# A change to a kernel

A Trainium2 kernel in Tile for eight cores. Each change is traced through the code before it is run; then its result is given, and at the end why.

## The inputs

From the reference program:

~~~python
kernel_name = 'mk_seq_preln_d1_jaxref_r8_a8cc95'
~~~

The reference program's inputs, by name, type and shape, before any split over the cores:

~~~text
L0_attn_x: bfloat16 [1, 2048, 256]
L0_attn_w_qkv: bfloat16 [384, 256]
L0_attn_w_proj: bfloat16 [256, 256]
L0_attn_q_gain: bfloat16 [16]
L0_ffn_w_router: bfloat16 [256, 8]
L0_ffn_w1: bfloat16 [8, 256, 176]
L0_ffn_w2: bfloat16 [8, 176, 256]
L0_ffn_w3: bfloat16 [8, 256, 176]
L0_ffn_ws1: bfloat16 [256, 352]
L0_ffn_ws2: bfloat16 [352, 256]
L0_ffn_ws3: bfloat16 [256, 352]
~~~

## The kernel

This version passes the check below. Lines that stand in the diff are not repeated here, as marked.

~~~python
import numpy as np
import ml_dtypes
import concourse.bass as bass
import concourse.tile as tile
from concourse import mybir
F32 = mybir.dt.float32
BF16 = mybir.dt.bfloat16
F16 = mybir.dt.float16
ACT = mybir.ActivationFunctionType
ALU = mybir.AluOpType
AX = mybir.AxisListType
T, D, H, KV, HD = 2048, 256, 16, 4, 16
E, F, FS = 8, 176, 352
HID = E * F + FS
NHT = 14
RMS_EPS = 1.1920929e-07
LN_EPS = 1e-5
SHIFT = 6.0
NEG = -30000.0
def input_shard_spec():
    return {}
def _rope():
    inv = (np.float32(1.0) / np.float32(10000.0) ** (np.arange(0, HD, 2, dtype=np.float32) / np.float32(HD))).astype(np.float32)
    fr = np.outer(np.arange(T, dtype=np.float32), inv).astype(np.float32)
    c, s = np.cos(fr).astype(np.float32), np.sin(fr).astype(np.float32)
    return np.concatenate([c, c, s, -s], axis=1)
def kernel(tc, ins, outs):
    nc = tc.nc
    out = outs[0]
    x = ins["L0_attn_x"][0]
    wqkv, wproj, gain = ins["L0_attn_w_qkv"], ins["L0_attn_w_proj"], ins["L0_attn_q_gain"]
    wr, w1, w2, w3 = ins["L0_ffn_w_router"], ins["L0_ffn_w1"], ins["L0_ffn_w2"], ins["L0_ffn_w3"]
    ws1, ws2, ws3 = ins["L0_ffn_ws1"], ins["L0_ffn_ws2"], ins["L0_ffn_ws3"]
    rope = _rope()
    ktab_np = np.ascontiguousarray(rope.reshape(16, 128, 32).transpose(1, 0, 2))
    qtab_np = np.ascontiguousarray(rope.reshape(2, 128, 8, 32).transpose(2, 1, 0, 3))
    ma = np.zeros((8, 128, 128), np.float16)
# ... lines 38 to 49 stand in the diff
    sel[8, E * F:HID] = 1.0
    ktab_d = nc.inline_tensor(ktab_np, name="ktab_c")
    qtab_d = nc.inline_tensor(qtab_np, name="qtab_c")
    ma_d = nc.inline_tensor(ma, name="ma_c")
# ... lines 54 to 62 stand in the diff
        pp = st.enter_context(tc.tile_pool(name="pp", bufs=4))
        ps_s = st.enter_context(tc.tile_pool(name="ps_s", bufs=3, space=bass.MemoryType.PSUM))
# ... lines 65 to 164 stand in the diff
            mv = wk.tile([128, n, 2], F32, name=f"mv{nm}", tag=f"mv{nm}")
            for t in range(n):
                nc.vector.bn_stats(out=bs[:, t, :], in_=src[:, t, :])
                nc.vector.bn_aggr(out=mv[:, t, :], in_=bs[:, t, :])
            return mv
        def mm_u(o, xTt, cols, n0, n1):
            for k in range(2):
                nc.tensor.matmul(out=o, lhsT=xTt[:, k, cols], rhs=WT[:, k, n0:n1], start=(k == 0), stop=False)
            for k in range(2):
                nc.tensor.matmul(out=o, lhsT=xTt[:, k, cols], rhs=MU[:, n0:n1], start=False, stop=(k == 1))
        def rope_into(eng, dst, kn, tab, n, hh, nm):
            a = wk.tile([128, n, hh, 16], F32, name=f"ra{nm}", tag=f"ra{nm}")
            b = wk.tile([128, n, hh, 16], F32, name=f"rb{nm}", tag=f"rb{nm}")
# ... lines 178 to 278 stand in the diff
            for t in range(2):
                pt = ps_m.tile([128, 2, 128], BF16, name="ptp", tag="m")
# ... lines 281 to 319 stand in the diff
            nc.vector.reciprocal(out=sg[:], in_=sg[:])
            cs = wk.tile([128, 1], F32, name="cs", tag="cs")
# ... lines 322 to 333 stand in the diff
                cp = pool.tile([128, 4, 128], F32, name="cp", tag=tg)
# ... lines 335 to 384 stand in the diff
            cc.remote_dma_broadcast_einops(every[:], o_sb[:], remote_sem=recv, repeat="R p b f -> S p b R f")
            cc.wait_inc(recv, 16, acquire=[every[:]])
        ov = out[0].rearrange("(b p c) d -> p b (c d)", b=2, p=128, c=8)
        nc.sync.dma_start(out=ov, in_=every.rearrange("p b c f -> p b (c f)"))
~~~

## The check

Each version is built for the chip and then run in the instruction-level simulator with its race detector on. The run must end, and the outputs must be finite and agree with the reference within bounds. A version can fail by a data race, a semaphore race, a deadlock, NaN or inf, wrong values, a read of memory that it has not written, or a refusal by the build. The simulator fills memory that was never written with NaN and refuses most reads of bytes that still belong to an earlier tile. Tile gives a tile its slot at its first write; tiles of one tag take their slots in the order in which the code first writes them, while other ready work may be reordered; a deadlock over slots is found when the kernel is built.

## Change 1, to the kernel above

~~~diff
--- before.py
+++ after.py
@@ -38,12 +38,10 @@
     mb = np.zeros((128, 4, 16), np.float16)
     kk = np.arange(128)
     for c in range(8):
-        for h in range(4):
-            for j in range(16):
-                ma[c, 32 * h + j] = np.where(kk > 8 * j + c, NEG, 0.0)
-    for h in range(4):
         for j in range(16):
-            mb[32 * h + j, :, j] = 1.0
+            ma[c, j] = np.where(kk > 8 * j + c, NEG, 0.0)
+    for j in range(16):
+        mb[j, :, j] = 1.0
     sel = np.zeros((9, NHT * 128), ml_dtypes.bfloat16)
     for e in range(E):
         sel[e, e * F:(e + 1) * F] = 1.0
@@ -54,9 +52,10 @@
     mb_d = nc.inline_tensor(mb, name="mb_c")
     sel_d = nc.inline_tensor(sel, name="sel_c")
     idh_d = nc.inline_tensor(np.eye(128, dtype=np.float16), name="idh_c")
+    idf_d = nc.inline_tensor(np.eye(128, dtype=np.float32), name="idf_c")
     idb_d = nc.inline_tensor(np.eye(128).astype(ml_dtypes.bfloat16), name="idb_c")
-    pid = nc.sync.partition_id()
     from contextlib import ExitStack
+    ET = mybir.EngineType
     with ExitStack() as st:
         cst = st.enter_context(tc.tile_pool(name="cst", bufs=1))
         wk = st.enter_context(tc.tile_pool(name="wk", bufs=2))
@@ -65,100 +64,112 @@
         ps_m = st.enter_context(tc.tile_pool(name="ps_m", bufs=1, space=bass.MemoryType.PSUM))
         ps_y = st.enter_context(tc.tile_pool(name="ps_y", bufs=1, space=bass.MemoryType.PSUM))
         w_sb = cst.tile([128, 3, 256], BF16, name="w_sb")
-        nc.sync.dma_start(out=w_sb[:], in_=wqkv.rearrange("(t p) d -> p t d", p=128))
         xT = [cst.tile([128, 2, 512], BF16, name=f"xT{c}") for c in range(4)]
         xt = [cst.tile([128, 4, 256], BF16, name=f"xt{c}") for c in range(4)]
         x_own = cst.tile([128, 2, 256], BF16, name="x_own")
         idh = cst.tile([128, 128], F16, name="idh")
         idb = cst.tile([128, 128], BF16, name="idb")
-        nc.scalar.dma_start(out=xt[0][:], in_=x[0:512, :].rearrange("(t p) d -> p t d", p=128))
-        nc.sync.dma_start_transpose(out=xT[0][:], in_=x[0:512, :])
-        nc.gpsimd.dma_start(out=idb[:], in_=idb_d[:, :])
-        nc.gpsimd.dma_start(out=idh[:], in_=idh_d[:, :])
+        idf = cst.tile([128, 128], F32, name="idf")
+        qtab = cst.tile([128, 2, 32], F32, name="qtab")
+        ktab = cst.tile([128, 16, 32], F32, name="ktab")
+        mas = cst.tile([128, 128], F16, name="mas")
+        mbs = cst.tile([128, 4, 16], F16, name="mbs")
+        gq = cst.tile([128, 16], BF16, name="gq")
+        wp_sb = cst.tile([128, 2, 256], BF16, name="wp_sb")
+        wr_sb = cst.tile([128, 2, 8], BF16, name="wr_sb")
+        sel_sb = cst.tile([9, NHT * 128], BF16, name="sel_sb")
+        w1_sb = cst.tile([128, 2, NHT * 128], BF16, name="w1_sb")
+        w3_sb = cst.tile([128, 2, NHT * 128], BF16, name="w3_sb")
+        w2_sb = cst.tile([128, NHT, 256], BF16, name="w2_sb")
+        wv = wqkv.rearrange("(t p) d -> p t d", p=128)
         xv = x.rearrange("(b p c) d -> c p b d", b=2, p=128, c=8)
-        nc.sync.dma_start(out=x_own[:], in_=xv[bass.ds(pid, 1)].rearrange("o p b d -> (o p) b d"))
-        qtab = cst.tile([128, 2, 32], F32, name="qtab")
-        nc.sync.dma_start(out=qtab[:], in_=qtab_d[bass.ds(pid, 1)].rearrange("o p b d -> (o p) b d"))
-        mas = cst.tile([128, 128], F16, name="mas")
-        nc.sync.dma_start(out=mas[:], in_=ma_d[bass.ds(pid, 1)].rearrange("o p k -> (o p) k"))
-        ktab = cst.tile([128, 16, 32], F32, name="ktab")
-        nc.scalar.dma_start(out=ktab[:], in_=ktab_d[:, :, :])
-        gq = cst.tile([128, 16], BF16, name="gq")
-        nc.scalar.dma_start(out=gq[:], in_=gain[:].partition_broadcast(128))
-        mbs = cst.tile([128, 4, 16], F16, name="mbs")
-        nc.scalar.dma_start(out=mbs[:], in_=mb_d[:, :, :])
-        for c in range(1, 4):
-            nc.sync.dma_start_transpose(out=xT[c][:], in_=x[512 * c:512 * (c + 1), :])
-            nc.scalar.dma_start(out=xt[c][:], in_=x[512 * c:512 * (c + 1), :].rearrange("(t p) d -> p t d", p=128))
-        wp_sb = cst.tile([128, 2, 256], BF16, name="wp_sb")
-        nc.gpsimd.dma_start(out=wp_sb[:], in_=wproj.rearrange("(t p) d -> p t d", p=128))
-        wr_sb = cst.tile([128, 2, 8], BF16, name="wr_sb")
-        nc.gpsimd.dma_start(out=wr_sb[:], in_=wr.rearrange("(k p) e -> p k e", p=128))
-        sel_sb = cst.tile([9, NHT * 128], BF16, name="sel_sb")
-        nc.gpsimd.dma_start(out=sel_sb[:], in_=sel_d[:, :])
-        w1_sb = cst.tile([128, 2, HID], BF16, name="w1_sb")
-        w3_sb = cst.tile([128, 2, HID], BF16, name="w3_sb")
-        w2_sb = cst.tile([128, NHT, 256], BF16, name="w2_sb")
-        for wsb, we, wsh in ((w1_sb, w1, ws1), (w3_sb, w3, ws3)):
-            for k in range(2):
-                nc.sync.dma_start(out=wsb[:, k, 0:E * F].rearrange("p (e f) -> p e f", e=E),
-                                  in_=we[:, 128 * k:128 * (k + 1), :].rearrange("e p f -> p e f"))
-            nc.sync.dma_start(out=wsb[:, :, E * F:], in_=wsh.rearrange("(k p) f -> p k f", p=128))
-        nc.sync.dma_start(out=w2_sb[:, 0:11, :], in_=w2[:, :, :].flatten_outer_dims().rearrange("(t p) d -> p t d", p=128))
-        nc.sync.dma_start(out=w2_sb[:, 11:13, :], in_=ws2[0:256, :].rearrange("(t p) d -> p t d", p=128))
-        nc.sync.dma_start(out=w2_sb[0:96, 13, :], in_=ws2[256:352, :])
+        with tc.manual_schedule(engines={ET.SP}):
+            nc.scalar.preload_act_table_set("natural_log_exp_and_others")
+            nc.sync.dma_start(out=w_sb[:, 2, :], in_=wv[:, 2, :])
+            nc.scalar.dma_start(out=idb[:], in_=idb_d[:, :])
+            nc.sync.dma_start_transpose(out=xT[0][:], in_=x[0:512, :])
+            nc.scalar.dma_start(out=xt[0][:], in_=x[0:512, :].rearrange("(t p) d -> p t d", p=128))
+            pid = nc.sync.partition_id()
+            nc.sync.dma_start(out=w_sb[:, 0:2, :], in_=wv[:, 0:2, :])
+            nc.sync.dma_start(out=x_own[:], in_=xv[bass.ds(pid, 1)].rearrange("o p b d -> (o p) b d"))
+            nc.scalar.dma_start(out=ktab[:], in_=ktab_d[:, :, :])
+            nc.scalar.dma_start(out=idh[:], in_=idh_d[:, :])
+            nc.sync.dma_start(out=qtab[:], in_=qtab_d[bass.ds(pid, 1)].rearrange("o p b d -> (o p) b d"))
+            nc.scalar.dma_start(out=gq[:], in_=gain[:].partition_broadcast(128))
+            nc.sync.dma_start(out=mas[:], in_=ma_d[bass.ds(pid, 1)].rearrange("o p k -> (o p) k"))
+            nc.sync.dma_start_transpose(out=xT[1][:], in_=x[512:1024, :])
+            nc.sync.dma_start(out=mbs[:], in_=mb_d[:, :, :])
+            nc.sync.dma_start(out=xt[1][:], in_=x[512:1024, :].rearrange("(t p) d -> p t d", p=128))
+            nc.sync.dma_start(out=wp_sb[:], in_=wproj.rearrange("(t p) d -> p t d", p=128))
+            for c in range(2, 4):
+                nc.sync.dma_start_transpose(out=xT[c][:], in_=x[512 * c:512 * (c + 1), :])
+                nc.sync.dma_start(out=xt[c][:], in_=x[512 * c:512 * (c + 1), :].rearrange("(t p) d -> p t d", p=128))
+            nc.sync.dma_start(out=wr_sb[:], in_=wr.rearrange("(k p) e -> p k e", p=128))
+            nc.sync.dma_start(out=idf[:], in_=idf_d[:, :])
+            nc.sync.dma_start(out=sel_sb[:], in_=sel_d[:, :])
+            for wsb, we, wsh in ((w1_sb, w1, ws1), (w3_sb, w3, ws3)):
+                for k in range(2):
+                    nc.sync.dma_start(out=wsb[:, k, 0:E * F].rearrange("p (e f) -> p e f", e=E),
+                                      in_=we[:, 128 * k:128 * (k + 1), :].rearrange("e p f -> p e f"))
+                nc.sync.dma_start(out=wsb[:, :, E * F:HID], in_=wsh.rearrange("(k p) f -> p k f", p=128))
+            nc.sync.dma_start(out=w2_sb[:, 0:11, :], in_=w2[:, :, :].flatten_outer_dims().rearrange("(t p) d -> p t d", p=128))
+            nc.sync.dma_start(out=w2_sb[:, 11:13, :], in_=ws2[0:256, :].rearrange("(t p) d -> p t d", p=128))
+            nc.sync.dma_start(out=w2_sb[0:96, 13, :], in_=ws2[256:352, :])
         ones = cst.tile([128, 128], BF16, name="ones")
-        nc.vector.memset(ones[:], 1.0)
         kpad = cst.tile([128, 16, 4, 32], F16, name="kpad")
         qpad = cst.tile([128, 2, 4, 4, 32], F16, name="qpad")
         vt = cst.tile([128, 16, 4, 17], F16, name="vt")
-        nc.gpsimd.memset(kpad[:], 0.0)
-        nc.gpsimd.memset(qpad[:], 0.0)
+        QTb = cst.tile([128, 2, 4, 4, 128], F16, name="QTb")
+        lneps = cst.tile([128, 1], F32, name="lneps")
+        nc.vector.memset(ones[:], 1.0)
+        nc.vector.memset(kpad[:], 0.0)
+        nc.vector.memset(kpad[:, :, :, 16:17], 1.0)
+        nc.vector.memset(QTb[:, 0], 0.0)
+        nc.gpsimd.memset(qpad[:, 0], 0.0)
         nc.gpsimd.memset(vt[:, :, :, 16:17], 1.0)
-        nc.gpsimd.memset(kpad[:, :, :, 16:17], 1.0)
+        nc.gpsimd.memset(lneps[:], LN_EPS)
         pdiag = [cst.tile([128, 16, 128], F16, name=f"pd{i}") for i in range(8)]
         for i in range(1, 8):
             nc.gpsimd.memset(pdiag[i][:, :, 0:16 * i], 0.0)
-        lneps = cst.tile([128, 1], F32, name="lneps")
-        nc.vector.memset(lneps[:], LN_EPS)
-        def rsqrt(o, i):
-            nc.scalar.activation(out=o, in_=i, func=ACT.Ln)
+        nc.gpsimd.memset(qpad[:, 1], 0.0)
+        nc.gpsimd.memset(QTb[:, 1], 0.0)
+        nc.gpsimd.memset(w1_sb[:, :, HID:], 0.0)
+        nc.gpsimd.memset(w3_sb[:, :, HID:], 0.0)
+        nc.gpsimd.memset(w2_sb[96:128, 13, :], 0.0)
+        def rsqrt(o, i, **kw):
+            nc.scalar.activation(out=o, in_=i, func=ACT.Ln, **kw)
             nc.scalar.activation(out=o, in_=o, func=ACT.Exp, scale=-0.5)
-        def ternary(src, nt, nm):
-            sb = cst.tile([128, nt * 2], BF16, name=f"{nm}_sb")
-            sf = cst.tile([128, nt * 2], F32, name=f"{nm}_sf")
-            thr = cst.tile([128, nt * 2], F32, name=f"{nm}_thr")
-            nthr = cst.tile([128, nt * 2], F32, name=f"{nm}_nthr")
+        def ternary(eng, src, n, nm):
+            sb = cst.tile([128, n * 2], BF16, name=f"{nm}_sb")
+            sf = cst.tile([128, n * 2], F32, name=f"{nm}_sf")
+            thr = cst.tile([128, n * 2], BF16, name=f"{nm}_thr")
+            nthr = cst.tile([128, n * 2], BF16, name=f"{nm}_nthr")
             sv = src.rearrange("p t (g k) -> p (t g) k", g=2)
             nc.vector.tensor_reduce(out=sf[:], in_=sv, axis=AX.X, op=ALU.add, apply_absolute_value=True)
             nc.vector.tensor_scalar(out=sb[:], in0=sf[:], scalar1=1.0 / 128, scalar2=1e-8, op0=ALU.mult, op1=ALU.max)
-            nc.vector.tensor_copy(out=sf[:], in_=sb[:])
-            nc.vector.tensor_scalar(out=thr[:], in0=sf[:], scalar1=257.0 / 512, scalar2=None, op0=ALU.mult)
-            nc.vector.tensor_scalar(out=nthr[:], in0=sf[:], scalar1=-257.0 / 512, scalar2=None, op0=ALU.mult)
-            a = cst.tile([128, nt, 256], BF16, name=f"{nm}_a")
-            b = cst.tile([128, nt, 256], BF16, name=f"{nm}_b")
-            wt = cst.tile([128, nt, 256], BF16, name=f"{nm}_wt")
-            av, bv = a.rearrange("p t (g k) -> p (t g) k", g=2), b.rearrange("p t (g k) -> p (t g) k", g=2)
-            for t in reversed(range(nt)):
-                for g in range(2):
-                    i = t * 2 + g
-                    nc.vector.tensor_scalar(out=av[:, i, :], in0=sv[:, i, :], scalar1=thr[:, i:i + 1], scalar2=sf[:, i:i + 1], op0=ALU.is_gt, op1=ALU.mult)
-                    nc.vector.tensor_scalar(out=bv[:, i, :], in0=sv[:, i, :], scalar1=nthr[:, i:i + 1], scalar2=sf[:, i:i + 1], op0=ALU.is_lt, op1=ALU.mult)
-                nc.vector.tensor_tensor(out=wt[:, t, :], in0=a[:, t, :], in1=b[:, t, :], op=ALU.subtract)
+            nc.vector.tensor_scalar(out=thr[:], in0=sb[:], scalar1=0.5, scalar2=None, op0=ALU.mult)
+            nc.vector.tensor_scalar(out=nthr[:], in0=sb[:], scalar1=-0.5, scalar2=None, op0=ALU.mult)
+            a = cst.tile([128, n * 2, 128], BF16, name=f"{nm}_a")
+            b = cst.tile([128, n * 2, 128], BF16, name=f"{nm}_b")
+            wt = cst.tile([128, n, 256], BF16, name=f"{nm}_wt")
+            bc = lambda s: s[:, :, None].to_broadcast([128, n * 2, 128])
+            nc.vector.tensor_tensor(out=a[:], in0=sv, in1=bc(thr), op=ALU.is_gt)
+            nc.vector.tensor_tensor(out=b[:], in0=sv, in1=bc(nthr), op=ALU.is_lt)
+            eng.tensor_tensor(out=a[:], in0=a[:], in1=b[:], op=ALU.subtract)
+            eng.tensor_tensor(out=wt.rearrange("p t (g k) -> p (t g) k", g=2), in0=a[:], in1=bc(sb), op=ALU.mult)
             return wt
-        wt = ternary(w_sb[:], 3, "tq")
         WT = cst.tile([128, 2, 384], BF16, name="WT")
         MU = cst.tile([128, 384], F16, name="MU")
-        def wT_rows(t):
-            pt = ps_s.tile([128, 2, 128], BF16, name="pt", tag="s")
-            for k in range(2):
-                nc.tensor.transpose(out=pt[:, k, :], in_=wt[:, t, 128 * k:128 * (k + 1)], identity=idb[:])
-            nc.vector.tensor_copy(out=WT[:, :, 128 * t:128 * (t + 1)], in_=pt[:])
-            pm = ps_s.tile([128, 128], F32, name="pm", tag="s")
-            for k in range(2):
-                nc.tensor.matmul(out=pm[:], lhsT=ones[:], rhs=WT[:, k, 128 * t:128 * (t + 1)], start=(k == 0), stop=(k == 1))
-            nc.scalar.mul(out=MU[:, 128 * t:128 * (t + 1)], in_=pm[:], mul=-1.0 / 256)
-        wT_rows(2)
+        def wT_rows(wt, t, n):
+            for s in range(n):
+                pt = ps_s.tile([128, 2, 128], BF16, name="pt", tag="s")
+                for k in range(2):
+                    nc.tensor.transpose(out=pt[:, k, :], in_=wt[:, s, 128 * k:128 * (k + 1)], identity=idb[:])
+                nc.scalar.copy(out=WT[:, :, 128 * (t + s):128 * (t + s + 1)], in_=pt[:])
+            pm = ps_s.tile([128, 128 * n], F32, name="pm", tag="s")
+            for k in range(2):
+                nc.tensor.matmul(out=pm[:], lhsT=ones[:], rhs=WT[:, k, 128 * t:128 * (t + n)], start=(k == 0), stop=(k == 1))
+            nc.scalar.mul(out=MU[:, 128 * t:128 * (t + n)], in_=pm[:], mul=-1.0 / 256)
         KT = cst.tile([128, 16, 128], F16, name="KT")
         def stats(src, n, nm):
             bs = wk.tile([128, n, 6], F32, name=f"bs{nm}", tag=f"bs{nm}")
@@ -178,101 +189,92 @@
             cc = tab[:, :, None, 0:16].to_broadcast([128, n, hh, 16])
             s1 = tab[:, :, None, 16:24].to_broadcast([128, n, hh, 8])
             s2 = tab[:, :, None, 24:32].to_broadcast([128, n, hh, 8])
-            eng.tensor_tensor(out=a[:], in0=kn[:], in1=cc, op=ALU.mult)
+            eng.tensor_tensor(out=a[:], in0=kn, in1=cc, op=ALU.mult)
             eng.tensor_tensor(out=b[:, :, :, 0:8], in0=kn[:, :, :, 8:16], in1=s1, op=ALU.mult)
             eng.tensor_tensor(out=b[:, :, :, 8:16], in0=kn[:, :, :, 0:8], in1=s2, op=ALU.mult)
             eng.tensor_tensor(out=dst, in0=a[:], in1=b[:], op=ALU.add)
-        def kv_chunk(c):
-            eng = nc.vector if c == 0 else nc.gpsimd
+        def kv_chunk(c, pool, tg, early):
+            kv = pool.tile([128, 4, 128], F32, name="kv", tag=tg)
+            for t in range(2):
+                mm_u(kv[:, t, :], xT[c], slice(128 * t, 128 * (t + 1)), 256, 384)
+            if not early:
+                yield
+            for t in range(2, 4):
+                mm_u(kv[:, t, :], xT[c], slice(128 * t, 128 * (t + 1)), 256, 384)
             mv = stats(xt[c], 4, "k")
-            kv = ps_m.tile([128, 4, 128], F32, name="kv", tag="m")
-            for t in range(4):
-                mm_u(kv[:, t, :], xT[c], slice(128 * t, 128 * (t + 1)), 256, 384)
+            ev = wk.tile([128, 4], F32, name="ev", tag="evk")
+            arg = wk.tile([128, 4, 5], F32, name="arg", tag="argk")
+            nc.vector.tensor_scalar(out=ev[:], in0=mv[:, :, 1], scalar1=LN_EPS, scalar2=RMS_EPS, op0=ALU.add, op1=ALU.mult)
+            nc.vector.tensor_scalar(out=arg[:, :, 4], in0=mv[:, :, 1], scalar1=LN_EPS, scalar2=1.0 / 256, op0=ALU.add, op1=ALU.mult)
+            yield
+            kv4 = kv[:, :, 0:64].rearrange("p t (h d) -> p t h d", h=4)
             sq = wk.tile([128, 4, 64], F32, name="sq", tag="sqk")
             nc.scalar.activation(out=sq[:], in_=kv[:, :, 0:64], func=ACT.Square)
             ss = wk.tile([128, 4, 4], F32, name="ss", tag="ssk")
             nc.vector.tensor_reduce(out=ss[:], in_=sq.rearrange("p t (h d) -> p t h d", h=4), axis=AX.X, op=ALU.add)
-            arg = wk.tile([128, 4, 5], F32, name="arg", tag="argk")
-            ev = wk.tile([128, 4], F32, name="ev", tag="evk")
-            nc.vector.tensor_scalar(out=ev[:], in0=mv[:, :, 1], scalar1=LN_EPS, scalar2=RMS_EPS, op0=ALU.add, op1=ALU.mult)
             nc.vector.scalar_tensor_tensor(out=arg[:, :, 0:4], in0=ss[:], scalar=1.0 / 16, in1=ev[:, :, None].to_broadcast([128, 4, 4]), op0=ALU.mult, op1=ALU.add)
-            nc.vector.tensor_scalar(out=arg[:, :, 4], in0=mv[:, :, 1], scalar1=LN_EPS, scalar2=1.0 / 256, op0=ALU.add, op1=ALU.mult)
+            yield
             rs = wk.tile([128, 4, 5], F32, name="rs", tag="rsk")
             rsqrt(rs[:], arg[:])
-            kn = wk.tile([128, 4, 4, 16], F32, name="kn", tag="kn")
-            nc.vector.tensor_tensor(out=kn[:], in0=kv[:, :, 0:64].rearrange("p t (h d) -> p t h d", h=4),
-                                    in1=rs[:, :, 0:4, None].to_broadcast([128, 4, 4, 16]), op=ALU.mult)
+            kb = rs[:, :, 0:4, None].to_broadcast([128, 4, 4, 16])
+            kdst = kpad[:, 4 * c:4 * c + 4, :, 0:16]
+            if early:
+                kr = wk.tile([128, 4, 4, 16], F32, name="kr", tag="kr")
+                rope_into(nc.vector, kr[:], kv4, ktab[:, 4 * c:4 * c + 4, :], 4, 4, "k")
+                nc.vector.tensor_tensor(out=kdst, in0=kr[:], in1=kb, op=ALU.mult)
+            else:
+                kn = wk.tile([128, 4, 4, 16], F32, name="kn", tag="kn")
+                nc.vector.tensor_tensor(out=kn[:], in0=kv4, in1=kb, op=ALU.mult)
+                rope_into(nc.gpsimd, kdst, kn[:], ktab[:, 4 * c:4 * c + 4, :], 4, 4, "k")
             nc.vector.tensor_tensor(out=vt[:, 4 * c:4 * c + 4, :, 0:16], in0=kv[:, :, 64:128].rearrange("p t (h d) -> p t h d", h=4),
                                     in1=rs[:, :, 4:5, None].to_broadcast([128, 4, 4, 16]), op=ALU.mult)
-            rope_into(eng, kpad[:, 4 * c:4 * c + 4, :, 0:16], kn, ktab[:, 4 * c:4 * c + 4, :], 4, 4, "k")
-            ktp = ps_m.tile([128, 4, 128], F16, name="ktp", tag="m")
+            yield
+            if not early:
+                yield
+                yield
+            ktp = pool.tile([128, 4, 128], F16, name="ktp", tag=tg)
             for t in range(4):
                 nc.tensor.transpose(out=ktp[:, t, :], in_=kpad[:, 4 * c + t, :, :].rearrange("p h d -> p (h d)"), identity=idh[:])
-            nc.vector.tensor_copy(out=KT[:, 4 * c:4 * c + 4, :], in_=ktp[:])
-        kv_chunk(0)
-        wT_rows(0)
-        wT_rows(1)
+            (nc.scalar.copy if early else nc.vector.tensor_copy)(out=KT[:, 4 * c:4 * c + 4, :], in_=ktp[:])
         g4 = cst.tile([128, 16], F32, name="g4")
-        nc.vector.tensor_scalar(out=g4[:], in0=gq[:], scalar1=0.25, scalar2=None, op0=ALU.mult)
-        gabs = cst.tile([128, 16], F32, name="gabs")
-        nc.scalar.activation(out=gabs[:], in_=gq[:], func=ACT.Abs)
-        for b in range(2):
-            nc.vector.tensor_scalar(out=qpad[:, b, :, :, 16].rearrange("p g h -> p h g"), in0=gabs.rearrange("p (h g) -> p h g", h=4),
-                                    scalar1=-4.0, scalar2=SHIFT, op0=ALU.mult, op1=ALU.add)
-        QT = cst.tile([128, 2, 4, 128], F16, name="QT")
+        gsh = cst.tile([128, 16], F32, name="gsh")
         xoT = cst.tile([128, 2, 256], BF16, name="xoT")
-        def q_block(b):
-            po = ps_s.tile([128, 2, 128], BF16, name="po", tag="s")
+        def q_block(b, pool, tg, early):
+            po = pool.tile([128, 2, 128], BF16, name="po", tag=tg)
             for k in range(2):
                 nc.tensor.transpose(out=po[:, k, :], in_=x_own[:, b, 128 * k:128 * (k + 1)], identity=idb[:])
-            nc.vector.tensor_copy(out=xoT[:, :, 128 * b:128 * (b + 1)], in_=po[:])
+            (nc.scalar.copy if early else nc.vector.tensor_copy)(out=xoT[:, :, 128 * b:128 * (b + 1)], in_=po[:])
             mv = stats(x_own[:, b:b + 1, :], 1, "q")
-            qp = ps_s.tile([128, 256], F32, name="qp", tag="s")
+            ev = wk.tile([128, 1], F32, name="evq", tag="evq")
+            nc.vector.tensor_scalar(out=ev[:], in0=mv[:, 0, 1:2], scalar1=LN_EPS, scalar2=RMS_EPS, op0=ALU.add, op1=ALU.mult)
+            nc.vector.tensor_copy(out=qpad[:, b, :, :, 16].rearrange("p g h -> p h g"), in_=gsh.rearrange("p (h g) -> p h g", h=4))
+            yield
+            qp = pool.tile([128, 256], F32, name="qp", tag=tg)
             mm_u(qp[:], xoT, slice(128 * b, 128 * (b + 1)), 0, 256)
+            yield
             sq = wk.tile([128, 256], F32, name="sqq", tag="sqq")
             nc.scalar.activation(out=sq[:], in_=qp[:], func=ACT.Square)
             ss = wk.tile([128, 16], F32, name="ssq", tag="ssq")
             nc.vector.tensor_reduce(out=ss[:], in_=sq.rearrange("p (h d) -> p h d", h=16), axis=AX.X, op=ALU.add)
-            ev = wk.tile([128, 1], F32, name="evq", tag="evq")
-            nc.vector.tensor_scalar(out=ev[:], in0=mv[:, 0, 1:2], scalar1=LN_EPS, scalar2=RMS_EPS, op0=ALU.add, op1=ALU.mult)
             nc.vector.tensor_scalar(out=ss[:], in0=ss[:], scalar1=1.0 / 16, scalar2=ev[:], op0=ALU.mult, op1=ALU.add)
+            yield
             rsqrt(ss[:], ss[:])
             nc.vector.tensor_tensor(out=ss[:], in0=ss[:], in1=g4[:], op=ALU.mult)
-            qn = wk.tile([128, 1, 16, 16], F32, name="qn", tag="qn")
-            nc.vector.tensor_tensor(out=qn[:, 0], in0=qp.rearrange("p (h d) -> p h d", h=16), in1=ss[:, :, None].to_broadcast([128, 16, 16]), op=ALU.mult)
-            qr = wk.tile([128, 1, 16, 16], F16, name="qr", tag="qr")
-            rope_into(nc.vector, qr[:], qn, qtab[:, b:b + 1, :], 1, 16, "q")
-            nc.vector.tensor_copy(out=qpad[:, b, :, :, 0:16].rearrange("p g h d -> p h g d"), in_=qr[:, 0].rearrange("p (h g) d -> p h g d", h=4))
-            qt = ps_s.tile([128, 4, 128], F16, name="qt", tag="s")
+            qr = wk.tile([128, 1, 16, 16], F32, name="qr", tag="qr")
+            rope_into(nc.vector, qr[:], qp[:, None, :].rearrange("p o (h d) -> p o h d", h=16), qtab[:, b:b + 1, :], 1, 16, "q")
+            nc.vector.tensor_tensor(out=qpad[:, b, :, :, 0:16].rearrange("p g h d -> p h g d"), in0=qr[:, 0].rearrange("p (h g) d -> p h g d", h=4),
+                                    in1=ss.rearrange("p (h g) -> p h g", h=4)[:, :, :, None].to_broadcast([128, 4, 4, 16]), op=ALU.mult)
+            yield
+            if not early:
+                yield
+            qt = pool.tile([128, 4, 128], F16, name="qt", tag=tg)
             for g in range(4):
                 nc.tensor.transpose(out=qt[:, g, :], in_=qpad[:, b, g, :, :].rearrange("p h d -> p (h d)"), identity=idh[:])
-            nc.vector.tensor_copy(out=QT[:, b], in_=qt[:])
-        q_block(0)
-        def attn_tile(b, t, yps, first, last):
-            i = t - 8 * b
-            diag = i >= 0
-            lo = 16 * i if diag else 0
-            pt = pdiag[i] if diag else pp.tile([128, 16, 128], F16, name="pt", tag="p")
-            for hp in range(2):
-                sp = ps_s.tile([128, 2, 4, 128], F32, name="sp", tag="s")
-                for h2 in range(2):
-                    h = 2 * hp + h2
-                    nc.tensor.matmul(out=sp[:, h2, :, lo:128], lhsT=KT[32 * h:32 * h + 17, t, :], rhs=QT[32 * h:32 * h + 17, b, :, lo:128],
-                                     start=True, stop=not diag, skip_group_check=True)
-                    if diag:
-                        nc.tensor.matmul(out=sp[:, h2, :, lo:lo + 16], lhsT=mas[32 * h:32 * h + 16, :], rhs=mbs[32 * h:32 * h + 16, :, :],
-                                         start=False, stop=True, skip_group_check=True)
-                nc.scalar.activation(out=pt[:, 8 * hp:8 * hp + 8, lo:128], in_=sp[:, :, :, lo:128].rearrange("p a g q -> p (a g) q"), func=ACT.Exp)
-            for hh in range(16):
-                nc.tensor.matmul(out=yps[:, hh, :], lhsT=pt[:, hh, :], rhs=vt[:, t, hh // 4, :], start=(first and hh == 0), stop=last, skip_group_check=True)
-        def attn_norm(b, yps):
-            rden = wk.tile([128, 16], F32, name="rden", tag="rden")
-            nc.vector.reciprocal(out=rden[:], in_=yps[:, :, 16])
-            yn = wk.tile([128, 16, 16], F16, name="yn", tag="yn")
-            nc.vector.tensor_tensor(out=yn[:], in0=yps[:, :, 0:16], in1=rden[:, :, None].to_broadcast([128, 16, 16]), op=ALU.mult)
-            return yn
+            for h in range(4):
+                eng = nc.scalar.copy if early and h % 2 else nc.vector.tensor_copy
+                eng(out=QTb[32 * h:32 * h + 32, b, h], in_=qt[32 * h:32 * h + 32])
         WpT = cst.tile([128, 2, 256], BF16, name="WpT")
-        wtp = ternary(wp_sb[:], 2, "tp")
+        wrc = cst.tile([128, 2, 8], F32, name="wrc")
         x1 = cst.tile([128, 2, 256], F32, name="x1")
         o_sb = cst.tile([128, 2, 256], BF16, name="o_sb")
         def wp_prep():
@@ -281,39 +283,92 @@
                 for k in range(2):
                     nc.tensor.transpose(out=pt[:, k, :], in_=wtp[:, t, 128 * k:128 * (k + 1)], identity=idb[:])
                 nc.vector.tensor_copy(out=WpT[:, :, 128 * t:128 * (t + 1)], in_=pt[:])
-        def post(b, yn, pool, tg):
+                yield
+            pw = ps_m.tile([128, 8], F32, name="pw", tag="m")
+            for k in range(2):
+                nc.tensor.matmul(out=pw[:], lhsT=ones[:], rhs=wr_sb[:, k, :], start=(k == 0), stop=(k == 1))
+            for k in range(2):
+                nc.vector.scalar_tensor_tensor(out=wrc[:, k, :], in0=pw[:], scalar=-1.0 / 256, in1=wr_sb[:, k, :], op0=ALU.mult, op1=ALU.add)
+            yield
+        yps = [None, None]
+        sps, pts = {}, {}
+        def scores(b, t, hp):
+            i = t - 8 * b
+            diag = i >= 0
+            lo = 16 * i if diag else 0
+            sp = ps_s.tile([128, 2, 4, 128], F32, name="sp", tag="s")
+            for h2 in range(2):
+                h = 2 * hp + h2
+                nc.tensor.matmul(out=sp[:, h2, :, lo:128], lhsT=KT[:, t, :], rhs=QTb[:, b, h, :, lo:128],
+                                 start=True, stop=not diag, skip_group_check=True)
+                if diag:
+                    nc.tensor.matmul(out=sp[:, h2, :, lo:lo + 16], lhsT=mas[:], rhs=mbs[:],
+                                     start=False, stop=True, skip_group_check=True)
+            sps[b, t, hp] = sp
+        def expo(b, t, hp):
+            i = t - 8 * b
+            lo = 16 * i if i >= 0 else 0
+            if hp == 0:
+                pts[b, t] = pdiag[i] if i >= 0 else pp.tile([128, 16, 128], F16, name="pt", tag="p")
+            sp = sps.pop((b, t, hp))
+            nc.scalar.activation(out=pts[b, t][:, 8 * hp:8 * hp + 8, lo:128], in_=sp[:, :, :, lo:128].rearrange("p a g q -> p (a g) q"), func=ACT.Exp)
+        def av(b, t, hp):
+            if t == 0 and hp == 0:
+                yps[b] = ps_y.tile([128, 16, 17], F32, name=f"y{b}", tag="y")
+            for hh in range(8 * hp, 8 * hp + 8):
+                nc.tensor.matmul(out=yps[b][:, hh, :], lhsT=pts[b, t][:, hh, :], rhs=vt[:, t, hh // 4, :],
+                                 start=(t == 0 and hh == 0), stop=(t == 8 * b + 7), skip_group_check=True)
+        def attn_norm(b):
+            rden = wk.tile([128, 16], F32, name="rden", tag="rden")
+            nc.vector.reciprocal(out=rden[:], in_=yps[b][:, :, 16])
+            yn = wk.tile([128, 16, 16], F16, name="yn", tag="yn")
+            nc.vector.tensor_tensor(out=yn[:], in0=yps[b][:, :, 0:16], in1=rden[:, :, None].to_broadcast([128, 16, 16]), op=ALU.mult)
+            return yn
+        def post(b, yn, pool, tg, tail):
             junk = wk.tile([128, 256], F32, name="junk", tag="junk")
             ssy = wk.tile([128, 1], F32, name="ssy", tag="ssy")
             nc.scalar.activation(out=junk[:], in_=yn.rearrange("p h d -> p (h d)"), func=ACT.Square, accum_out=ssy[:])
             nc.vector.tensor_scalar(out=ssy[:], in0=ssy[:], scalar1=1.0 / 256, scalar2=RMS_EPS * 256, op0=ALU.mult, op1=ALU.add)
-            rsqrt(ssy[:], ssy[:])
             yt = pool.tile([128, 2, 128], F16, name="ytp", tag=tg)
             for k in range(2):
                 nc.tensor.transpose(out=yt[:, k, :], in_=yn[:, 8 * k:8 * k + 8, :].rearrange("p h d -> p (h d)"), identity=idh[:])
             yT = wk.tile([128, 2, 128], F16, name="yT", tag="yT")
             nc.vector.tensor_copy(out=yT[:], in_=yt[:])
+            yield
+            rsqrt(ssy[:], ssy[:])
             pr = pool.tile([128, 256], F32, name="pr", tag=tg)
             for k in range(2):
                 nc.tensor.matmul(out=pr[:], lhsT=yT[:, k, :], rhs=WpT[:, k, :], start=(k == 0), stop=(k == 1))
             nc.vector.scalar_tensor_tensor(out=x1[:, b, :], in0=pr[:], scalar=ssy[:], in1=x_own[:, b, :], op0=ALU.mult, op1=ALU.add)
             mv = stats(x1[:, b:b + 1, :], 1, "l")
+            yield
+            yield
+            x1p = pool.tile([128, 2, 128], F32, name="x1p", tag=tg)
+            for k in range(2):
+                nc.tensor.transpose(out=x1p[:, k, :], in_=x1[:, b, 128 * k:128 * (k + 1)], identity=idf[:])
             r2 = wk.tile([128, 1], F32, name="r2", tag="r2")
-            nc.scalar.activation(out=r2[:], in_=mv[:, 0, 1:2], func=ACT.Ln, bias=lneps[:])
-            nc.scalar.activation(out=r2[:], in_=r2[:], func=ACT.Exp, scale=-0.5)
+            rsqrt(r2[:], mv[:, 0, 1:2], bias=lneps[:])
             hl = wk.tile([128, 256], F16, name="hl", tag="hl")
             nc.vector.tensor_scalar(out=hl[:], in0=x1[:, b, :], scalar1=mv[:, 0, 0:1], scalar2=r2[:], op0=ALU.subtract, op1=ALU.mult)
+            x1T = wk.tile([128, 2, 128], F32, name="x1T", tag="x1T")
+            (nc.scalar.copy if tail else nc.vector.tensor_copy)(out=x1T[:], in_=x1p[:])
+            nr2 = wk.tile([128, 1], F32, name="nr2", tag="nr2")
+            nc.vector.tensor_scalar(out=nr2[:], in0=r2[:], scalar1=-1.0, scalar2=None, op0=ALU.mult)
+            yield
             ht = pool.tile([128, 2, 128], F16, name="htp", tag=tg)
             for k in range(2):
                 nc.tensor.transpose(out=ht[:, k, :], in_=hl[:, 128 * k:128 * (k + 1)], identity=idh[:])
             hT = wk.tile([128, 2, 128], F16, name="hT", tag="hT")
             nc.vector.tensor_copy(out=hT[:], in_=ht[:])
+            yield
             lg = pool.tile([128, 8], F32, name="lg", tag=tg)
             for k in range(2):
-                nc.tensor.matmul(out=lg[:], lhsT=hT[:, k, :], rhs=wr_sb[:, k, :], start=(k == 0), stop=(k == 1))
+                nc.tensor.matmul(out=lg[:], lhsT=x1T[:, k, :], rhs=wrc[:, k, :], start=(k == 0), stop=(k == 1))
+            yield
+            sg = wk.tile([128, 8], F32, name="sg", tag="sg")
+            nc.scalar.activation(out=sg[:], in_=lg[:], func=ACT.Exp, scale=nr2[:])
             lgs = wk.tile([128, 8], F32, name="lgs", tag="lgs")
             nc.vector.tensor_copy(out=lgs[:], in_=lg[:])
-            sg = wk.tile([128, 8], F32, name="sg", tag="sg")
-            nc.scalar.activation(out=sg[:], in_=lgs[:], func=ACT.Exp, scale=-1.0)
             mx = wk.tile([128, 8], F32, name="mx", tag="mx")
             nc.vector.max(out=mx[:], in_=lgs[:])
             nc.vector.tensor_scalar(out=sg[:], in0=sg[:], scalar1=1.0, scalar2=None, op0=ALU.add)
@@ -322,12 +377,16 @@
             nc.vector.scalar_tensor_tensor(out=sg[:], in0=lgs[:], scalar=mx[:, 1:2], in1=sg[:], op0=ALU.is_ge, op1=ALU.mult, accum_out=cs[:])
             nc.vector.reciprocal(out=cs[:], in_=cs[:])
             cb = wk.tile([128, 16], BF16, name="cb", tag="cb")
-            nc.gpsimd.memset(cb[:, 8:16], 0.5)
-            nc.vector.tensor_scalar(out=cb[:, 0:8], in0=sg[:], scalar1=cs[:], scalar2=0.5, op0=ALU.mult, op1=ALU.mult)
+            half = 1.0 if tail else 0.5
+            nc.gpsimd.memset(cb[:, 8:16], half)
+            nc.vector.tensor_scalar(out=cb[:, 0:8], in0=sg[:], scalar1=cs[:], scalar2=half, op0=ALU.mult, op1=ALU.mult)
+            yield
+            yield
             ct = pool.tile([16, 128], BF16, name="ctp", tag=tg)
             nc.tensor.transpose(out=ct[:], in_=cb[:], identity=idb[:])
             cT = wk.tile([9, 128], BF16, name="cT", tag="cT")
             nc.vector.tensor_copy(out=cT[:], in_=ct[0:9, :])
+            yield
             cbc = wk.tile([128, NHT, 128], BF16, name="cbc", tag="cbc")
             for g in range(4):
                 n = min(4, NHT - 4 * g)
@@ -335,50 +394,85 @@
                 for s in range(n):
                     m = 4 * g + s
                     nc.tensor.matmul(out=cp[:, s, :], lhsT=sel_sb[:, 128 * m:128 * (m + 1)], rhs=cT[:], start=True, stop=True)
-                nc.vector.tensor_copy(out=cbc[:, 4 * g:4 * g + n, :], in_=cp[:, 0:n, :])
+                (nc.scalar.copy if tail else nc.vector.tensor_copy)(out=cbc[:, 4 * g:4 * g + n, :], in_=cp[:, 0:n, :])
+                yield
             hb = wk.tile([128, NHT, 128], BF16, name="hb", tag="hb")
             for m2 in range(7):
                 ab = pool.tile([128, 2, 2, 128], F32, name="ab", tag=tg)
                 for s in range(2):
                     m = 2 * m2 + s
-                    M = 128 if m < 13 else 96
                     for q, wsb in enumerate((w1_sb, w3_sb)):
                         for k in range(2):
-                            nc.tensor.matmul(out=ab[0:M, q, s, :], lhsT=wsb[:, k, 128 * m:128 * m + M], rhs=hT[:, k, :],
+                            nc.tensor.matmul(out=ab[:, q, s, :], lhsT=wsb[:, k, 128 * m:128 * m + 128], rhs=hT[:, k, :],
                                              start=(k == 0), stop=(k == 1))
+                yield
                 th = wk.tile([128, 2, 128], F16, name="th", tag="th")
-                t1 = wk.tile([128, 2, 128], F32, name="t1", tag="t1")
-                for (r0, r1, s0, s1) in (((0, 128, 0, 2),) if m2 < 6 else ((0, 128, 0, 1), (0, 96, 1, 2))):
-                    ps, ss = slice(r0, r1), slice(s0, s1)
-                    nc.scalar.activation(out=th[ps, ss], in_=ab[ps, 0, ss], func=ACT.Tanh, scale=0.5)
-                    nc.vector.scalar_tensor_tensor(out=t1[ps, ss], in0=th[ps, ss], scalar=1.0, in1=ab[ps, 0, ss], op0=ALU.add, op1=ALU.mult)
-                    nc.vector.tensor_tensor(out=t1[ps, ss], in0=t1[ps, ss], in1=ab[ps, 1, ss], op=ALU.mult)
-                    nc.vector.tensor_tensor(out=hb[ps, 2 * m2 + s0:2 * m2 + s1], in0=t1[ps, ss], in1=cbc[ps, 2 * m2 + s0:2 * m2 + s1], op=ALU.mult)
+                t1 = wk.tile([128, 2, 128], F16, name="t1", tag="t1")
+                if tail:
+                    nc.scalar.activation(out=th[:], in_=ab[:, 0], func=ACT.Silu)
+                    nc.vector.tensor_tensor(out=t1[:], in0=th[:], in1=ab[:, 1], op=ALU.mult)
+                else:
+                    nc.scalar.activation(out=th[:], in_=ab[:, 0], func=ACT.Tanh, scale=0.5)
+                    t0 = wk.tile([128, 2, 128], F32, name="t0", tag="t0")
+                    nc.vector.scalar_tensor_tensor(out=t0[:], in0=th[:], scalar=1.0, in1=ab[:, 0], op0=ALU.add, op1=ALU.mult)
+                    nc.vector.tensor_tensor(out=t1[:], in0=t0[:], in1=ab[:, 1], op=ALU.mult)
+                (nc.vector if tail else nc.gpsimd).tensor_tensor(out=hb[:, 2 * m2:2 * m2 + 2], in0=t1[:], in1=cbc[:, 2 * m2:2 * m2 + 2], op=ALU.mult)
+                yield
+            if not tail:
+                yield
+                yield
             y2 = pool.tile([128, 256], F32, name="y2", tag=tg)
             for m in range(NHT):
-                M = 128 if m < 13 else 96
-                nc.tensor.matmul(out=y2[:], lhsT=hb[0:M, m, :], rhs=w2_sb[0:M, m, :], start=(m == 0), stop=(m == NHT - 1))
+                nc.tensor.matmul(out=y2[:], lhsT=hb[:, m, :], rhs=w2_sb[:, m, :], start=(m == 0), stop=(m == NHT - 1))
             nc.vector.tensor_tensor(out=o_sb[:, b, :], in0=y2[:], in1=x1[:, b, :], op=ALU.add)
-        y0 = ps_y.tile([128, 16, 17], F32, name="y0", tag="y")
-        for t in range(8):
-            attn_tile(0, t, y0, t == 0, t == 7)
-            if t == 1:
-                kv_chunk(1)
-            if t == 3:
-                q_block(1)
-            if t == 4:
-                kv_chunk(2)
-            if t == 6:
-                wp_prep()
-        yn0 = attn_norm(0, y0)
-        kv_chunk(3)
-        y1 = ps_y.tile([128, 16, 17], F32, name="y1", tag="y")
-        for t in range(16):
-            attn_tile(1, t, y1, t == 0, t == 15)
-            if t == 3:
-                post(0, yn0, ps_m, "m")
-        yn1 = attn_norm(1, y1)
-        post(1, yn1, ps_s, "s")
+        def drain(g):
+            for _ in g:
+                pass
+        wtk = ternary(nc.vector, w_sb[:, 2:3, :], 1, "tk")
+        wT_rows(wtk, 2, 1)
+        gk = kv_chunk(0, ps_s, "s", True)
+        next(gk)
+        nc.vector.tensor_scalar(out=g4[:], in0=gq[:], scalar1=0.25, scalar2=None, op0=ALU.mult)
+        nc.vector.tensor_scalar(out=gsh[:], in0=gq[:], scalar1=4.0, scalar2=None, op0=ALU.mult)
+        nc.vector.scalar_tensor_tensor(out=gsh[:], in0=gq[:], scalar=-4.0, in1=gsh[:], op0=ALU.mult, op1=ALU.min)
+        nc.vector.tensor_scalar(out=gsh[:], in0=gsh[:], scalar1=SHIFT, scalar2=None, op0=ALU.add)
+        wtq = ternary(nc.vector, w_sb[:, 0:2, :], 2, "tq")
+        wT_rows(wtq, 0, 2)
+        gqb = q_block(0, ps_s, "s", True)
+        next(gqb)
+        drain(gk)
+        drain(gqb)
+        wtp = ternary(nc.gpsimd, wp_sb[:], 2, "tp")
+        from collections import deque
+        steps = [(b, t, hp) for b in range(2) for t in range(8 * b + 8) for hp in range(2)]
+        fill = deque([kv_chunk(1, ps_m, "m", False), q_block(1, ps_m, "m", False), wp_prep(),
+                      kv_chunk(2, ps_m, "m", False), kv_chunk(3, ps_m, "m", False)])
+        def unit():
+            while fill:
+                try:
+                    next(fill[0])
+                    return
+                except StopIteration:
+                    fill.popleft()
+        with tc.manual_schedule(engines={ET.PE, ET.Activation}):
+            scores(*steps[0])
+            scores(*steps[1])
+            for n, s in enumerate(steps):
+                expo(*s)
+                if n + 2 < len(steps):
+                    scores(*steps[n + 2])
+                if n >= 1:
+                    av(*steps[n - 1])
+                    if steps[n - 1] == (0, 7, 1):
+                        fill.append(post(0, attn_norm(0), ps_m, "m", False))
+                unit()
+                if n < 8:
+                    unit()
+            av(*steps[-1])
+            while fill:
+                unit()
+            nc.scalar.preload_act_table_set("natural_log_exp_and_others")
+            drain(post(1, attn_norm(1), ps_s, "s", True))
         every = cst.tile([128, 2, 8, 256], BF16, name="every")
         with tc.collective(replica_groups=[list(range(8))], shared_outs=[every[:]], sems=1) as cc:
             (recv,) = cc.sems
~~~

### Trace

1. Hunks, in order.
- Constants: `ma`, `mb` keep only rows 0..15. `idf_d` is new and `pid` moves.
- Loads are reordered inside `manual_schedule(engines={ET.SP})`. `w1_sb`/`w3_sb` are padded to 1792 columns, and zero memsets are added. `QT` becomes the block form `QTb`.
- `ternary` is rewritten with bf16 thresholds and split into tk, tq and tp. `wT_rows` takes n.
- `rope_into` takes an AP. `kv_chunk` and `q_block` become generators with pool/tag arguments. `gsh` replaces `gabs`.
- `wp_prep` adds `pw`/`wrc`. Attention splits into `scores`/`expo`/`av`.
- `post` becomes a generator: logits come from `x1T` and `wrc`, and the tail uses Silu. Driver: `fill` deque under manual order of PE and Activation.

2. Does dropping the replicated mask rows break the mask? The matmul is now `lhsT=mas[:], rhs=mbs[:]` over 128 rows. Rows 16..127 of both arrays are `np.zeros`. Row j gives `ma[c, j, kk]` to column j only, so output (kk, g, j) is NEG exactly where kk > 8j+c. Same values.

3. Do full-height scores mix heads? `QTb[32 * h:32 * h + 32, b, h]` receives only head h's 32 rows, and the other 96 rows of that h block come from `memset(QTb[:, 0])` and `memset(QTb[:, 1])`. KT row 32h+16 is 1.0 from the kpad memset and meets the shift in qpad column 16. Columns 17..31 are zero on both sides. Each product is head h alone.

4. Shift: `gsh` = 4g, then min(-4g, 4g) = -4|g|, then + SHIFT. This equals the old `gabs*-4+SHIFT`. It is written before the first `next(gqb)`, and read with the same (h g) split.

5. Threshold moves from 257/512·s to 0.5·s: do results differ? `sb` is bf16, and halving it is exact. The weights are bf16 too (loaded by `nc.sync.dma_start` with no cast). The next bf16 above 0.5s lies at ratio 1+1/m with m in 128..255, so at least 1+1/255, while the old cut was 1+1/256. No bf16 weight falls between. The set chosen is identical, and (a-b)·sb is exact. The gpsimd form for tp has SBUF operands only.

6. PSUM space: sp is 2·4·128·4 = 4096 B, two banks. Three slots make 6, plus one for `m` and one for `y`: 8 banks. `pm` at n=2 is 1024 B. Each `sp[:, h2]` is exactly one 2 KiB bank, so `start=True` for h2=1 leaves h2=0's bits alone. The mask matmul follows its own opening matmul, as accumulation needs.

7. SBUF growth: QTb 8192 against 2048, idf 512, padding 256; the rest is small work tiles. Within the limit.

8. Early slot order of tag `s`: pt, pm, kv, pt, pt, pm, po, ktp, qp, qt on three slots. kv stays live through pt, pt, pm, po. Does its release need anything later? Its readers are Square, rope and `vt`, which depend on xT, xt, ktab and WT columns 256:384 only. The other two slots serve pt..po meanwhile. No cycle.

9. Main loop slots: at n, `expo(n)` precedes `scores(n+2)`, so live sp tiles are n+1 and n+2 beside the one just read. Three suffice. `pp` has four slots; a tile is done after `av(b,t,1)`, one step behind. For `y`: `av(0,7,1)` is at n=16, `attn_norm(0)` is issued in that same iteration, and y1 is first written at n=17. The order is executable.

10. Does the fill supply data before its reader in code order? Two units per trip while n<8, then one.
- A late kv_chunk has six yields, so KT chunk 1 is written in unit 7. `scores(0,4,0)` is step 8, issued at n=6 after 12 units. Good.
- q_block(1) has five yields: units 7..11, ending in 12. `scores(1,0,0)` is issued at n=14, after 22 units. Good.
- wp_prep takes 12..14 and finishes in 15. kv 2 ends in unit 21 (n=12), kv 3 in unit 27 (n=18). Their scores are at n=30 and n=38.
- post(0), appended at n=16, begins in unit 27, after WpT and wrc. Thirty nexts end near n=47, and `while fill` drains any rest.

11. Tag `m` has one slot; do two generators interleave on it? `unit` advances only `fill[0]`, so tiles follow one another. Inside kv_chunk, `ktp` comes after all kv reads. In post, the readers of `pr`, `x1p`, `ht`, `lg`, `ct`, `cp`, `ab` stand before the next tile in code. PE and Activation keep code order, so no wait points backwards.

12. The y accumulation: `start=(t == 0 and hh == 0)` clears the bank's bits once. The Trainium skill's PSUM page says a matmul without the flag overwrites where the bit is clear, so hh 1..15, the hp=1 half included, overwrite at t=0 and add after. PE order is t, hp ascending. The values stand.

13. Rope before scaling in the early path: rotation is linear and `kb`/`ss` are constant within a head, so scaling afterwards agrees. Operands: one PSUM input (`kv4`, `qp`) and one SBUF table on the Vector engine. Late chunks give gpsimd `kn`, an SBUF tile, so the rule that GpSimd has no PSUM access is kept.

14. Router: `pw` sums wr over both k halves into every partition; wrc = wr - mean. x1·wrc = (x1-mu)·wr. `Exp` with `scale=nr2` = -r2 gives exp(-logit). `lgs` lacks the positive factor r2, and `max`/`is_ge` per token are unaffected by it. `nr2` is written before use; x1T, wrc and idf are all F32.

15. FFN padding: columns 1760..1791 of w1/w3 are zero, w2 rows 96..127 of block 13 are zero, so `ab` is finite and hb is 0 there. DMA and memset ranges are disjoint (`E * F:HID` against `HID:`). Non-tail: (1+tanh(a/2))·a·b with half 0.5. Tail: silu·b with 1.0. Equal. The `hb` multiply on gpsimd reads t1 and cbc, both SBUF.

16. Transposing DMAs are all on `nc.sync`, one stream, so the corruption between streams does not arise. `pid` is taken on SP ahead of its three users. DVE and ACT share `qt`, yet copies h=0..3 lie in different quadrants, which the PSUM page permits.

17. The causal zeros: `pdiag[i]` columns 0:16i are zeroed and `expo` writes only lo:128, in both b passes. Reuse by b=1 is ordered by tile tracking.

18. Weighing: no fault found. The riskiest new access is `scores(0,4,0)` on chunk 1 of KT, supplied by the deque; it closes because `if n < 8: unit()` has run 12 units against 7 needed. What remains is builder acceptance of `preload_act_table_set`, `manual_schedule` and Silu, which the lines do not decide. The forecast is a pass.

Verdict before the run: it passes the check (chance of passing: 77 in 100).

### Result

The version passed the check.

## Why change 1 passed

A near version read memory that it had not written, or went out of bounds:

~~~text
concourse.bass_interp.WorkerFailure: Worker process crashed during simulation: 1 (exit code 1), 2 (exit code 1), 3 (exit code 1), 4 (exit code 1), 5 (exit code 1), 6 (exit code 1), 7 (exit code 1), 8 (exit code 1)
Worker 1 raised RuntimeError: Attempt to read data for sbuf tensor KT_208 (id: 46) accessed memory that's uninitialized
(The other workers' errors are in this exception's `raised`, and on stderr.)
~~~

From that version to this one:

~~~diff
--- before.py
+++ after.py
@@ -467,4 +467,6 @@
                         fill.append(post(0, attn_norm(0), ps_m, "m", False))
                 unit()
+                if n < 8:
+                    unit()
             av(*steps[-1])
             while fill:
~~~

The place where this version could most easily break is the hand-fixed order of `scores` against the generators that fill `KT`. Tile takes the dependencies of a tile from the code order of its accesses, also for the late copies into `KT`, which run on the Vector engine outside the hand-fixed engines; and `KT` has no memset.

A late `kv_chunk` has six yields, so chunk 1 of `KT` is copied in unit 7. `scores(0,4,0)` is step 8 and reads `KT[:, 4, :]`. It is issued at n=6, before that trip's `unit()`.

With `if n < 8: unit()`, trips 0 to 5 have run 12 units by then, and chunk 1 is written. Without it only 6 have run. The transposes and copy of chunk 1 then come just after the read, in unit 7. Dependencies follow code order, so no wait can turn that around. The near version's message, uninitialized `KT_208`, names the tensor but not the instruction; the count settles it, since step 8 is the only read of `KT` that stands ahead of its write there (step 9 is issued at n=7, after unit 7).

Recounted, the other reads were already covered at one unit per trip. `QTb` for b=1 ends in unit 12, before n=14. Chunks 2 and 3 end in units 21 and 27, before n=30 and n=38. The rule comes from the code and the message.

On a chip. No chip run of this version is shown, and a pass in the simulator leaves that open.

The trace in hindsight. The forecast was right. Step 10 decided it: 7 units needed, 12 run before `scores(0,4,0)` at n=6; step 18 named that access and the line that closes it. The other unit numbers recount correctly, as do the 30 nexts of `post` ending at n=47.

Step 8 is false in "WT columns 256:384 only": `mm_u` also reads `MU[:, n0:n1]`, written from the first `pm`. That `pm` comes before `kv` in the slot order, so no cycle follows.

Step 5 holds without the input dtypes: `w_sb` and `wp_sb` are BF16 tiles, so the weights that are compared are bf16.

The result settles step 18's doubt over `preload_act_table_set`, `manual_schedule` and Silu in the build and simulator.

To carry over. When a change feeds producers piecemeal through a queue beside a hand-ordered loop, count the queue steps up to each producer's last write and compare them with those already run when its first reader is issued. Count the trip's own step as too late if it follows the read.
